# A change to a kernel

A Trainium2 kernel in raw Bass. Each change is traced through the code before it is run; then its result is given, and at the end why.

## The inputs

From the reference program:

~~~python
kernel_name = 'mk_seq_preln_d1_jaxref_r4_5a07e1'
~~~

The reference program's inputs, by name, type and shape:

~~~text
L0_attn_x: float32 [8, 1024, 256]
L0_attn_W_q: float32 [256, 256]
L0_attn_W_k: float32 [256, 256]
L0_attn_W_v: float32 [256, 256]
L0_attn_W_o: float32 [256, 256]
L0_attn_log_c: float32 []
L0_attn_beta: float32 []
L0_attn_attention_bias: float32 []
L0_ffn_kernel: bfloat16 [256, 256]
L0_ffn_input_scale: float32 [1]
L0_ffn_kernel_scale: float32 [1]
L0_ffn_bias: bfloat16 [256]
~~~

## The kernel

This version passes the check below. Parts that the changes do not touch are left out, as marked.

~~~python
import math
from contextlib import ExitStack
import concourse.bass as bass
from concourse import mybir
ALU = mybir.AluOpType
ACT = mybir.ActivationFunctionType
AX = mybir.AxisListType
F32 = mybir.dt.float32
BF16 = mybir.dt.bfloat16
I32 = mybir.dt.int32
P = 128
ACT_SET = "natural_log_exp_and_others"
EPS = 1e-5
# ... lines 14 to 17 left out
B, S, D = 8, 1024, 256
H, DH = 16, 16
HG, HPG = 4, 4
GT = 4
GTOK = GT * P
NG = B * S // GTOK
KT = S // P
RD = 18
RU = 19
HB = 32
# ... lines 28 to 30 left out
STEPS = HG * KT
N = NG * STEPS
UNIT = 4
RING = 4
# ... lines 35 to 37 left out
PROJECT_SLOTS = 35
# ... lines 39 to 68 left out
def hold(eng, passed):
    eng.sem_inc(passed, 1)
def _sb(nc, ctx, name, shape, dt=F32):
    return ctx.enter_context(nc.sbuf_tensor(name, shape, dt))
def _sem(nc, ctx, name):
    return ctx.enter_context(nc.semaphore(name))
def emit_setup(nc, g):
    with ExitStack() as ctx:
        def sb(name, shape, dt=F32):
            return _sb(nc, ctx, name, shape, dt)
# ... lines 79 to 86 left out
        w_in, s_in, k_in = (_sem(nc, ctx, n) for n in ("w_in", "s_in", "k_in"))
        consts, wt_ps, sc_ps, wt_done = (_sem(nc, ctx, n) for n in ("consts", "wt_ps", "sc_ps", "wt_done"))
        v_steps, a_steps, to_act, to_dve, g_steps = (
            _sem(nc, ctx, n) for n in ("v_steps", "a_steps", "to_act", "to_dve", "g_steps"))
        with nc.Block() as block:
# ... lines 92 to 100 left out
            def _(pool):
# ... lines 102 to 104 left out
                step.mark(pool.memset(g.sel[:, :], 0.0))
# ... lines 106 to 111 left out
                for h in range(HPG):
                    ins = pool.affine_select(out=g.sel[:, :], in_=g.sel[:, :], compare_op=ALU.not_equal, fill=1.0,
                                             base=-(HB * h + RU - 1), pattern=[[0, P]], channel_multiplier=1)
                    if h < HPG - 1:
# ... lines 116 to 119 left out
            def _(pe):
                pe.wait_ge(consts, 5)
                pe.wait_ge(s_in, 16 * 6)
                pe.matmul(g.ps[:, 0, 0:5], ones_r[:, :], srow[:, 0:5], start=True, stop=True).then_inc(sc_ps, 1)
                pe.matmul(g.ps[:, 1, 0:D], ones_rb[:, :], brow[:, :], start=True, stop=True).then_inc(sc_ps, 1)
                pe.wait_ge(w_in, 16 * 4)
                for k in range(4):
                    for oc in range(2):
                        for dc in range(2):
                            ins = pe.transpose(g.ps[:, 2 + k, dc * D + oc * P:dc * D + oc * P + P],
# ... lines 130 to 132 left out
            def _(act):
# ... lines 134 to 139 left out
                act.activation(t[:, 10:12], t[:, 8:10], ACT.Ln, bias=1.0).then_inc(to_dve, 1)
                do(2, t[:, 12:13], g.C_SP, ACT.Ln)
                act.wait_ge(to_dve, 3)
                act.activation(t[:, 13:14], t[:, 12:13], ACT.Exp, scale=0.5).then_inc(to_dve, 1)
                do(3, t[:, 16:17], t[:, 15:16], ACT.Ln, bias=1.0)
                act.activation(t[:, 17:18], t[:, 15:16], ACT.Ln, scale=-1.0, bias=1.0).then_inc(to_dve, 1)
                act.activation(g.EAB, t[:, 18:19], ACT.Exp).then_inc(to_dve, 1)
                for k in range(4):
                    act.wait_ge(wt_ps, k + 1)
                    dst = g.wT[:, :, k * D:(k + 1) * D] if k < 3 else g.woT[:, :, :]
                    act.activation(dst, g.ps[:, 2 + k, :].rearrange("p (c o) -> p c o", c=2),
                                   ACT.Copy).then_inc(wt_done, 1)
            @block.vector
            def _(v):
                step = Steps(v, v_steps, 0)
                v.wait_ge(sc_ps, 2)
                step(v.tensor_copy(t[:, 0:5], g.ps[:, 0, 0:5]))
                v.tensor_copy(g.bias_b[:, :], g.ps[:, 1, 0:D])
# ... lines 158 to 172 left out
                step(v.tensor_scalar(t[:, 14:15], g.ISQC, -EPS, None, ALU.add))
# ... lines 174 to 203 left out
def at(table, slot, half):
    return [key for key, where in table.items() if where == (slot, half) or (half, where) == (1, (slot, BOTH))]
def begun(table, slot):
    return [key for key, where in table.items() if where == (slot, BOTH)]
# ... lines 208 to 210 left out
def project_stage(nc, ctx, g, a, uses):
    def sb(name, shape, dt=F32):
        return _sb(nc, ctx, name, shape, dt)
# ... lines 214 to 216 left out
    xnT = sb("xnT", [P, 2, GTOK])
# ... lines 218 to 222 left out
    rows = sb("rows", [P, 2, GT, H, HB])
# ... lines 224 to 227 left out
    (x_in, xn_rdy, n_rdy, e_rdy, v_rdy, rows_rdy, amax_rdy, amax_r_rdy, d_steps, o_steps) = (
        _sem(nc, ctx, "pr_" + n) for n in (
# ... lines 230 to 238 left out
    def sync(sp, n, k):
        if k == 0 and n == 0:
            sp.dma_start(xt[:, :, :], g.x_g[0]).then_inc(x_in, 16)
        if k == 6 and n + 1 < NG:
            sp.wait_ge(a.b7_filled, uses.after(("X", n, 1)))
            sp.dma_start(xt[:, :, :], g.x_g[n + 1]).then_inc(x_in, 16)
        if k == 34:
            b, u = n // 2, n % 2
            toks = slice(u * GTOK, (u + 1) * GTOK)
            kts = slice(u * GT, (u + 1) * GT)
            sp.wait_ge(a.b7_copied, uses.after(("R", n, 7)))
            sp.dma_start(g.q_d[b, :, :, toks], a.q_T[:, n % 3]).then_inc(a.stored, 16)
            sp.dma_start(g.k_d[b, :, :, toks], a.k_T[:, b % 2, :, toks]).then_inc(a.stored, 16)
            sp.wait_ge(v_rdy, 2 * n + 2)
            sp.dma_start(g.v_d[b, :, kts, :], a.vals[:, b % 2, kts].rearrange("p k c r -> p k (c r)")).then_inc(
                a.stored, 16)
            sp.wait_ge(rows_rdy, 2 * n + 2)
            sp.dma_start(g.rk_d[b, :, :, kts], a.rk[:, b % 2, :, kts]).then_inc(a.stored, 16)
    def tensor(pe, n, key, part=None):
        kind, i = key
        bank = g.ps[:, 7, :]
        if part != 1:
            if uses.before((kind, n, i)):
                pe.wait_ge(a.b7_copied, uses.before((kind, n, i)))
            if kind == "X" and i == 0:
                pe.wait_ge(xn_rdy, n + 1)
            if kind == "R" and i % HG == 0:
                pe.wait_ge(rows_rdy, 2 * n + i // HG + 1)
# ... lines 267 to 269 left out
        elif kind == "M":
# ... lines 271 to 274 left out
        elif kind == "R":
            qk, hg = i // HG, i % HG
            for t in halves(part, range(GT)):
                ins = pe.transpose(bank[:, t * P:(t + 1) * P],
                                   rows[:, qk, t, hg * HPG:(hg + 1) * HPG, :].rearrange("p h r -> p (h r)"),
                                   g.ident[:, :])
        elif i == 0:
# ... lines 282 to 286 left out
        if part != 0:
            ins.then_inc(a.b7_filled, 1)
    def copy(v, n, key):
        kind, i = key
        b, u = n // 2, n % 2
        bank = g.ps[:, 7, :]
        v.wait_ge(a.b7_filled, uses.after((kind, n, i)))
        if kind == "X":
            v.tensor_copy(xnT[:, i, :], bank).then_inc(a.b7_copied, 1)
        elif kind == "M":
            t, half = i // 2, i % 2
            v.tensor_copy(qkv[:, t, 24 * half:24 * (half + 1), :].rearrange("p h d -> p (h d)"),
                          bank[:, 0:384]).then_inc(a.b7_copied, 1)
        elif kind == "R":
            qk, hg = i // HG, i % HG
            if i == 0 and n >= 3:
                v.wait_ge(a.pv_done, STEPS * (n - 2))
                v.wait_ge(a.stored, 64 * n)
            if qk == 0:
                v.tensor_copy(a.q_T[:, n % 3, hg, :], bank).then_inc(a.b7_copied, 1)
            else:
                v.tensor_copy(a.k_T[:, b % 2, hg, u * GTOK:(u + 1) * GTOK], bank).then_inc(a.b7_copied, 1)
        elif i == 0:
            v.tensor_reduce(amax_r[:, :], bank[0:2 * H, 0:P], AX.X, ALU.max).then_inc(amax_r_rdy, 1)
            v.wait_ge(amax_r_rdy, n + 1)
            v.sem_inc(a.b7_copied, 1)
        else:
# ... lines 314 to 316 left out
            v.sem_inc(a.b7_copied, 1)
# ... lines 318 to 320 left out
            for j, (uq, uk) in enumerate(pairs):
                step.mark(v.tensor_reduce(prod[:, j, 0:HG], prod[:, j, :].rearrange("p (g h) -> p g h", g=HG), AX.X,
                                          ALU.max))
            step.settle()
            for j, (uq, uk) in enumerate(pairs):
                o = ((2 * b + uq) * 2 + uk) * HG
                step.mark(v.tensor_scalar(a.opens[:, o:o + HG], prod[:, j, 0:HG], EPS, None, ALU.is_gt))
            step.settle()
            assert step.n == (4 if u == 0 else 10)
            v.sem_inc(a.open_rdy, 1)
    def scalar(act, n, k):
        if k == 19:
            act.wait_ge(n_rdy, n + 1)
            act.activation(e[:, :, :], nrm[:, :, :], ACT.Exp, scale=g.M2SC).then_inc(e_rdy, 1)
    def vector(v, n, k):
        b, u = n // 2, n % 2
        step = Steps(v, d_steps, 3 + PER * n + sum(count for slot, count in OWN.items() if slot < k))
        yqk, ssqk = y[:, :, 0:2 * H], ss[:, :, 0:2 * H]
        if k == 0:
# ... lines 340 to 346 left out
            step(v.tensor_scalar(veps[:, :], mv[:, :, 1], EPS, None, ALU.add))
# ... lines 348 to 355 left out
        if k in (9, 11, 13, 16):
            t = {9: 0, 11: 1, 13: 2, 16: 3}[k]
            v.wait_ge(a.b7_copied, uses.after(("M", n, 2 * t + 1)))
# ... lines 359 to 361 left out
            if t == GT - 1:
                step(v.tensor_scalar(ss[:, :, :], ss[:, :, :], EPS * EPS, None, ALU.max))
# ... lines 364 to 369 left out
        if k == 19:
            step(v.tensor_scalar(vg[:, :, :], y[:, :, 2 * H:], g.ZS, 1.0, ALU.mult, ALU.min))
            step(v.tensor_scalar(vg[:, :, :], vg[:, :, :], g.EAB, None, ALU.mult))
            if b >= 2:
                v.wait_ge(a.pv_done, 2 * STEPS * (b - 1))
                v.wait_ge(a.stored, 64 * n)
            for odd in range(2):
                v.tensor_tensor(a.vals[:, b % 2, u * GT:(u + 1) * GT, :, VW * odd:VW * odd + DH],
                                qkv[:, :, 2 * H + odd::2, :],
                                vg[:, :, odd::2].unsqueeze(3).broadcast_to([P, GT, H // 2, DH]),
# ... lines 380 to 394 left out
        if k == 22:
            if n >= 4:
                v.wait_ge(a.stored, 64 * n)
# ... lines 398 to 402 left out
        if k == 23:
            for qk in range(2):
                v.tensor_tensor(rows[:, qk, :, :, 0:DH], qkv[:, :, qk * H:(qk + 1) * H, :],
                                f[:, :, qk * H:(qk + 1) * H].unsqueeze(3).broadcast_to([P, GT, H, DH]),
# ... lines 407 to 412 left out
def finish_stage(nc, ctx, g, prefix, on, b7_filled, b7_copied, uses):
    def sb(name, shape, dt=F32):
        return _sb(nc, ctx, prefix + name, shape, dt)
# ... lines 416 to 418 left out
    ocT = sb("ocT", [P, 2, GTOK])
# ... lines 420 to 427 left out
    (f_in, oc_rdy, xq_rdy, yb_rdy, res_rdy, res_out, steps_v) = (_sem(nc, ctx, prefix + n) for n in (
        "in", "oc", "xq", "yb", "res", "out", "steps_v"))
    psb = g.ps[:, 7, :].bitcast(BF16)
# ... lines 431 to 440 left out
    def tensor(pe, n, key, part=None):
        kind, i = key
        bank = g.ps[:, 7, :]
        if part != 1:
            if uses.before((kind, n, i)):
                pe.wait_ge(b7_copied, uses.before((kind, n, i)))
# ... lines 447 to 454 left out
        elif kind == "W":
# ... lines 456 to 460 left out
        elif kind == "Q":
            for dc in halves(part, range(2)):
                for t in range(GT):
                    ins = pe.transpose(psb[:, dc * GTOK + t * P:dc * GTOK + (t + 1) * P],
# ... lines 465 to 471 left out
        if part != 0:
            ins.then_inc(b7_filled, 1)
    def copy(v, n, key):
        kind, i = key
        bank = g.ps[:, 7, :]
        v.wait_ge(b7_filled, uses.after((kind, n, i)))
        two = slice(2 * i, 2 * i + 2)
        if kind == "T":
            v.tensor_copy(ocT[:, i, :], bank).then_inc(b7_copied, 1)
        elif kind == "W":
# ... lines 482 to 484 left out
                    v.wait_ge(res_out, 16 * n)
            v.tensor_tensor(x1[:, two, :].rearrange("p t d -> p (t d)"),
                            xt[:, two, :].rearrange("p t d -> p (t d)"), bank, ALU.add).then_inc(b7_copied, 1)
        elif kind == "Q":
            v.tensor_copy(xqT[:, :, :], psb.rearrange("p (c n) -> p c n", c=2)).then_inc(b7_copied, 1)
        else:
            v.tensor_scalar(yb[:, two, :].rearrange("p t d -> p (t d)"), bank, g.S_OUT, None,
                            ALU.mult).then_inc(b7_copied, 1)
    def vector(v, n, k, on_rdy=None):
        step = Steps(v, steps_v, PER * n + sum(count for slot, count in OWN.items() if slot < k))
        if k == 3:
            if on_rdy is not None:
                v.wait_ge(*on_rdy)
            step(v.tensor_tensor(sq[:, :, :, :], on[:, :, :, :], on[:, :, :, :], ALU.mult))
        if k == 4:
            step(v.tensor_reduce(ss[:, :, :], sq[:, :, :, :], AX.X, ALU.add))
            step(v.tensor_scalar(ss[:, :, :], ss[:, :, :], EPS * EPS, None, ALU.max))
        if k == 6:
            root_guess(v, step, ss[:, :, :], y[:, :, :])
            newton(v, step, ss[:, :, :], y[:, :, :], y2[:, :, :], 3)
            step(v.tensor_scalar(y[:, :, :], y[:, :, :], g.ZS, 1.0, ALU.mult, ALU.min))
        if k == 8:
            v.tensor_tensor(scaled[:, :, :, :].rearrange("p t h d -> p (t h) d"),
                            on[:, :, :, :].rearrange("p t h d -> p (t h) d"),
                            y[:, :, :].rearrange("p t h -> p (t h)").unsqueeze(2).broadcast_to([P, GT * H, DH]),
                            ALU.mult).then_inc(oc_rdy, 1)
        if k == 20:
            v.wait_ge(b7_copied, uses.after(("W", n, 1)))
            for t in range(GT):
                step.mark(v.bn_stats(stats[:, t, :], x1[:, t, :]))
            step.settle()
            for t in range(GT):
                step.mark(v.bn_aggr(mv[:, t, :], stats[:, t, :]))
            step.settle()
            step(v.tensor_scalar(veps[:, :], mv[:, :, 1], EPS, None, ALU.add))
        if k == 21:
            root_guess(v, step, veps[:, :], rstd[:, :])
            newton(v, step, veps[:, :], rstd[:, :], rtmp[:, :], 3)
        if k == 22:
            for t in range(GT):
                step.mark(v.tensor_scalar(xb[:, t, :], x1[:, t, :], mv[:, t, 0:1], rstd[:, t:t + 1],
                                          ALU.subtract, ALU.mult))
            step.settle()
        if k == 23:
            step(v.tensor_scalar(vf, xb[:, :, :].rearrange("p t d -> p (t d)"), g.INV_SIN, None, ALU.mult))
            step(v.tensor_scalar(sp1.bitcast(I32), vf.bitcast(I32), 0x7F800000, None, ALU.bitwise_and))
        if k == 24:
            step(v.tensor_scalar(sp1, sp1, 2.0 ** -6, 1.5 * 2.0 ** 20, ALU.max, ALU.mult))
            step(v.tensor_tensor(sp2, vf, sp1, ALU.add))
        if k == 25:
            v.tensor_tensor(xq[:, :, :].rearrange("p t d -> p (t d)"), sp2, sp1, ALU.subtract).then_inc(xq_rdy, 1)
        if k == 27:
            step(v.tensor_reduce(rmax[:, :], xt[:, :, :], AX.X, ALU.max, apply_absolute_value=True))
            step(v.tensor_scalar(rmax[:, :], rmax[:, :], FLT_MAX / 464.001, 0.0, ALU.mult, ALU.mult))
        if k == 32:
            v.wait_ge(b7_copied, uses.after(("Y", n, 1)))
            step(v.tensor_tensor(yb[:, :, :], yb[:, :, :], g.bias_b[:, :].unsqueeze(1).broadcast_to([P, GT, D]),
                                 ALU.add))
            for t in range(GT):
                ins = v.scalar_tensor_tensor(x1[:, t, :], yb[:, t, :], rmax[:, t:t + 1], x1[:, t, :],
                                             ALU.add, ALU.add)
            ins.then_inc(res_rdy, 1)
        assert step.n == OWN.get(k, 0), (k, step.n)
    p = Shared()
    p.sync, p.tensor, p.copy, p.vector, p.stored, p.oc_rdy = sync, tensor, copy, vector, res_out, oc_rdy
    return p
def emit_layer(nc, g):
    with ExitStack() as ctx:
        def sb(name, shape, dt=F32):
            return _sb(nc, ctx, name, shape, dt)
        a = Shared()
        a.q_T = sb("q_T", [P, 3, HG, GTOK])
        a.k_T = sb("k_T", [P, 2, HG, S])
        a.vals = sb("vals", [P, 2, KT, H // 2, PW])
        a.rk = sb("rk", [P, 2, H, KT])
        a.opens = sb("opens", [1, NG * 2 * HG], I32)
        rqb = sb("rqb", [P, HPG, GTOK])
        U = sb("U", [P, RING, HPG, GTOK])
        OTs = sb("OTs", [P, GTOK])
        den = sb("den", [P, GT * HPG])
# ... lines 565 to 577 stand in the diff
            if s % KT == SUM_STEPS % KT and half == 0:
                x = HG * G + (s - SUM_STEPS) // KT
                if 0 <= x < NG * HG and G < NG:
                    found.append(("S", x // HG, x % HG))
            found += [(kind, n, i) for n, k in finished(G, s) for kind, i in at(FINISH_USES, k, half)]
            found += [(kind, n, i) for n, k in projected(G, s) for kind, i in at(PROJECT_USES, k, half)]
            return found
        def projected(G, s):
            return [(n, k) for n, k in ((G + 2, s + EARLY), (G + 3, s + EARLY - STEPS))
                    if n < NG and 0 <= k < PROJECT_SLOTS]
        def finished(G, s):
            return [(n, k) for n, k in ((G - 2, s + STEPS), (G - 1, s)) if n >= 0 and 0 <= k < FINISH_SLOTS]
        LEAD = PROJECT_LAG + PROJECT_SLOTS
        LAGS = 0, PROJECT_LAG, LEAD - EARLY
        def before_steps(k):
            return [(n, k - lag) for n, lag in enumerate(LAGS) if 0 <= k - lag < PROJECT_SLOTS]
        def use_before_steps(k, half):
            return [(kind, n, i) for n, slot in before_steps(k) for kind, i in at(PROJECT_USES, slot, half)]
        uses = Uses()
        for k in range(LEAD):
            for half in range(2):
                for key in use_before_steps(k, half):
                    uses.add(key)
        first_use = {}
        for n in range(N):
            first_use[n] = len(uses.place)
            for half in range(2):
                for key in in_step(n // STEPS, n % STEPS, half):
                    uses.add(key)
        LAST = NG - 1
        after = [(n, k) for s in range(FINISH_SLOTS) for n, k in ((LAST - 1, s + STEPS), (LAST, s))
                 if k < FINISH_SLOTS]
        tail = [(kind, n, i) for n, k in after for half in range(2) for kind, i in at(FINISH_USES, k, half)]
        tail.insert(0, ("S", LAST, HG - 1))
        for key in tail:
            uses.add(key)
        project = project_stage(nc, ctx, g, a, uses)
        finish = finish_stage(nc, ctx, g, "fi_", on, a.b7_filled, a.b7_copied, uses)
        def split(n):
            return n // STEPS, (n % STEPS) // KT, n % KT
        def banks(n):
            return (2 if n % 2 else 0), 1
        def place(n, h):
            return (h + 2) % HPG if n % 2 else h
        def chunk(n):
            return g.ps[:, 2 * (n % 2):2 * (n % 2) + 4, :].rearrange("p b n -> p (b n)")
        def opened(n):
            G, hg, kt = split(n)
            return (G * 2 + kt // UNIT) * HG + hg
        def flags_of(n):
            G, hg, kt = split(n)
            return max(G, 2 * (G // 2) + kt // UNIT) + 1
# ... lines 630 to 640 stand in the diff
                        project.sync(sp, m, k)
                for m, k in after:
                    finish.sync(sp, m, k)
                sp.wait_ge(a.stored, 64 * NG)
                sp.wait_ge(finish.stored, 16 * NG)
            @block.tensor
            def _(pe):
                def distances(n, second):
                    if n >= N:
                        return
                    G, hg, kt = split(n)
                    b, pair = G // 2, banks(n)[second]
                    if not second:
# ... lines 654 to 662 stand in the diff
                                        a.q_T[HB * h:HB * h + RD, G % 3, hg, :], start=True, stop=True)
                    if second:
                        ins.then_inc(d_rdy, 1)
                def values(n):
                    G, hg, kt = split(n)
                    b = G // 2
                    pe.wait_ge(exp_done, n + 1)
                    pe.wait_ge(project.v_rdy, 2 * (2 * b + kt // 4 + 1))
                    if kt == 0 and n >= KT:
                        pe.wait_ge(ot_done, n // KT)
                    for h in range(HPG):
                        ins = pe.matmul(g.ps[HB * h:HB * h + VW, 6, :], a.vals[:, b % 2, kt, (hg * HPG + h) // 2, DH * (h % 2):DH * (h % 2) + VW],
                                        U[:, n % RING, place(n, h), :], start=kt == 0, stop=kt == KT - 1)
                    ins.then_inc(pv_done, 1)
                def turn_sums(G, hg):
                    x = HG * G + hg
                    pe.wait_ge(a.b7_copied, uses.before(("S", G, hg)))
                    pe.wait_ge(ot_done, x + 1)
                    for t in range(GT):
                        ins = pe.transpose(g.ps[:, 7, t * P:(t + 1) * P], OTs[:, t * P:(t + 1) * P], g.ident[:, :])
                    ins.then_inc(a.b7_filled, 1)
                def use(kind, n, i, part=None):
                    if kind == "S":
                        turn_sums(n, i)
                    elif (kind, i) in FINISH_USES:
                        finish.tensor(pe, n, (kind, i), part)
                    else:
                        project.tensor(pe, n, (kind, i), part)
# ... lines 691 to 713 stand in the diff
                            use(*key)
                distances(0, 0)
                distances(0, 1)
# ... lines 717 to 724 stand in the diff
                    both = [(kind, m, i) for m, k in projected(G, s) for kind, i in begun(PROJECT_USES, k)]
                    both += [(kind, m, i) for m, k in finished(G, s) for kind, i in begun(FINISH_USES, k)]
                    for key in in_step(G, s, 0):
                        use(*key)
                    for key in both:
                        use(*key, 0)
                    unused = not in_step(G, s, 0) + in_step(G, s, 1)
                    if unused:
                        keep_busy(first_use[n])
                    if n >= 1:
                        values(n - 1)
                    for key in in_step(G, s, 1):
                        use(*key, 1 if key in both else None)
                    if unused:
                        keep_busy(first_use[n])
                values(N - 1)
                for key in tail:
                    use(*key)
                pe.wait_ge(max_steps, 4)
                pe.wait_ge(a.b7_copied, len(uses.place))
                pe.matmul(g.ps[0:1, 7, 0:1], red[:, 0:1], ones_c[:, :], start=True, stop=True).then_inc(flag_ps, 1)
            @block.scalar
            def _(act):
# ... lines 748 to 770 stand in the diff
                for k in range(LEAD):
                    for n, slot in before_steps(k):
                        project.scalar(act, n, slot)
                for n0 in range(0, N, UNIT):
                    o = opened(n0)
                    act.wait_ge(a.open_rdy, flags_of(n0))
                    hold(act, passed_act)
                    is_open = act.value_load(a.opens[0:1, o:o + 1], min_val=0, max_val=1)
                    with act.If(is_open > 0):
# ... lines 780 to 786 stand in the diff
                v.memset(a.vals[:, :, :, :, DH:VW], 0.0).then_inc(zeroed, 1)
                v.wait_ge(zeroed, 1)
                for kt in range(KT):
                    for half in range(2):
                        ones = a.vals[half * 64:half * 64 + 64, :, kt, :, DH + 2 * kt + half]
# ... lines 792 to 798 stand in the diff
                    for h in range(HPG):
                        ins = v.tensor_scalar(U[:, n % RING, place(n, h), :], rqb[:, h, :],
# ... lines 801 to 818 stand in the diff
                        v.wait_ge(a.b7_filled, uses.after(("S", (x - 1) // HG, (x - 1) % HG)))
                    v.tensor_copy(OTs[:, :], g.ps[:, 6, :]).then_inc(ot_done, 1)
                def normalise(G, hg):
                    x = HG * G + hg
                    step = Steps(v, sum_steps, 2 * x)
                    pairs = g.ps[:, 7, :].rearrange("p (a r) -> p a r", r=2 * VW)
                    sums = pairs[:, :, DH:DH + 2 * NS].rearrange("p a (b r) -> p a b r", b=2)
                    v.wait_ge(a.b7_filled, uses.after(("S", G, hg)))
                    step(v.tensor_reduce(den[:, :].rearrange("p (a b) -> p a b", b=2), sums, AX.X, ALU.add))
                    v.tensor_reduce(cm[:, x:x + 1], pairs[:, :, DH:DH + 2 * NS], AX.XY, ALU.max)
                    step(v.reciprocal(den[:, :], den[:, :]))
                    for odd in range(2):
                        v.tensor_tensor(on[:, :, hg * HPG + odd:(hg + 1) * HPG:2, :],
                                        pairs[:, :, odd * (2 * VW - DH):odd * (2 * VW - DH) + DH].rearrange(
                                            "p (t c) r -> p t c r", t=GT),
                                        den[:, odd::2].rearrange("p (t c) -> p t c", t=GT).unsqueeze(3).broadcast_to(
                                            [P, GT, HPG // 2, DH]), ALU.mult).then_inc(on_done, 1)
                    v.wait_ge(on_done, 2 * x + 2)
                    v.sem_inc(a.b7_copied, 1)
                def copy(kind, n, i):
                    if kind == "S":
                        normalise(n, i)
                    elif (kind, i) in FINISH_USES:
                        finish.copy(v, n, (kind, i))
                    else:
                        project.copy(v, n, (kind, i))
                def unit(n0, is_open):
                    for n in range(n0, n0 + UNIT):
# ... lines 847 to 852 stand in the diff
                            copy_sums(n // KT - 1)
                        for key in in_step(G, s, 1):
                            copy(*key)
                        for m, k in finished(G, s):
                            finish.vector(v, m, k)
                        for m, k in projected(G, s):
                            project.vector(v, m, k)
                for k in range(LEAD):
                    for half in range(2):
                        for key in use_before_steps(k, half):
                            copy(*key)
                    for n, slot in before_steps(k):
                        project.vector(v, n, slot)
                for n0 in range(0, N, UNIT):
                    o = opened(n0)
                    v.wait_ge(a.open_rdy, flags_of(n0))
# ... lines 869 to 882 stand in the diff
                for m, k in after:
                    for half in range(2):
                        for kind, i in at(FINISH_USES, k, half):
                            copy(kind, m, i)
                    finish.vector(v, m, k)
                v.wait_ge(past_rdy, 1)
                v.tensor_scalar(red[:, 1:2], g.NEGB, -EXPONENT_MAX / THETA_MAX, None, ALU.is_lt).then_inc(max_steps, 1)
                v.tensor_reduce(red[:, 0:1], cm[:, :], AX.X, ALU.max).then_inc(max_steps, 1)
                v.wait_ge(max_steps, 2)
                v.tensor_scalar(red[:, 0:1], red[:, 0:1], past[:, :], None, ALU.is_gt).then_inc(max_steps, 1)
                v.wait_ge(max_steps, 3)
                v.tensor_tensor(red[:, 0:1], red[:, 0:1], red[:, 1:2], ALU.add).then_inc(max_steps, 1)
                v.wait_ge(flag_ps, 1)
                v.tensor_copy(g.flag[:, :], g.ps[0:1, 7, 0:1]).then_inc(max_steps, 1)
def emit_general(nc, g):
    with ExitStack() as ctx:
        def sb(name, shape, dt=F32):
            return _sb(nc, ctx, name, shape, dt)
        Qs, Ks = sb("Qs", [HB, P]), sb("Ks", [HB, S])
        Vs, Rs = sb("Vs", [P, KT, DH + 1]), sb("Rs", [P, KT])
        ones_s, diag = sb("ones_s", [P, P]), sb("diag", [P, KT, P])
        rqc, least, shift = sb("rqc", [P, 1]), sb("least", [P, 1]), sb("shift", [P, 1])
        X, Z, T = sb("X", [P, S]), sb("Z", [P, S]), sb("T", [P, S])
        WT = sb("WT", [P, KT, P])
        Og, rsum = sb("Og", [P, DH]), sb("rsum", [P, 1])
        gin, p_rdy, v_rdy, a_rdy, gout = (_sem(nc, ctx, "ge_" + n) for n in ("in", "p_rdy", "v_rdy", "a_rdy", "out"))
        passed_sp = _sem(nc, ctx, "ge_passed_sp")
        gv, ga, ga_ones = (_sem(nc, ctx, "ge_" + n) for n in ("v_steps", "a_steps", "ones"))
        GIN = 16 * 4
        def steps(eng, body, stored=None):
            needed = eng.value_load(g.flag[0:1, 0:1], min_val=0, max_val=2 * P)
            with eng.If(needed > 0):
                with eng.Fori(0, B) as b:
                    with eng.Fori(0, HG) as hg:
                        with eng.Fori(0, HPG // 2) as c:
                            with eng.Fori(0, 2) as odd:
                                with eng.Fori(0, KT) as t:
                                    body(b, hg, c, odd, t, (((b * HG + hg) * 2 + c) * 2 + odd) * KT + t)
                if stored is not None:
                    eng.wait_ge(stored, 16 * (B * H * KT + 1))
        with nc.Block() as block:
            @block.sync
            def _(sp):
                def body(b, hg, c, odd, t, n):
                    sp.wait_ge(gout, 16 * (n + 1))
                    hold(sp, passed_sp)
                    sp.dma_start(Qs[0:RU, :], g.q_d[bass.ds(b, 1), bass.ds((c * 2 + odd) * HB, RU), bass.ds(hg, 1),
                                                    bass.ds(t * P, P)].rearrange("a r c s -> (a r) (c s)")).then_inc(gin, 16)
                    sp.dma_start(Ks[0:RU, :], g.k_d[bass.ds(b, 1), bass.ds((c * 2 + odd) * HB, RU), bass.ds(hg, 1), :].rearrange(
                        "a r c s -> (a r) (c s)")).then_inc(gin, 16)
                    sp.dma_start(Vs[:, :, 0:DH], g.v_d[bass.ds(b, 1), :, :, bass.ds((hg * 2 + c) * PW + odd * VW, DH)].rearrange(
                        "a p k d -> (a p) k d")).then_inc(gin, 16)
                    sp.dma_start(Rs[:, :], g.rk_d[bass.ds(b, 1), :, bass.ds((hg * 2 + c) * 2 + odd, 1), :].rearrange(
                        "a p d k -> (a p) (d k)")).then_inc(gin, 16)
                    sp.wait_ge(v_rdy, 8 * n + 8)
                    hold(sp, passed_sp)
                    sp.dma_start(g.o_d[bass.ds(b, 1), bass.ds(t, 1), :, bass.ds(((hg * 2 + c) * 2 + odd) * DH, DH)].rearrange(
                        "a c p d -> (a c p) d"), Og[:, :]).then_inc(gout, 16)
                sp.sem_inc(gout, 16)
                steps(sp, body, gout)
            @block.tensor
            def _(pe):
                def body(b, hg, c, odd, t, n):
                    pe.wait_ge(gin, GIN * (n + 1))
                    pe.wait_ge(v_rdy, 8 * n + 1)
                    for half in range(2):
                        ks = slice(half * 512, (half + 1) * 512)
                        pe.matmul(g.ps[:, half, :], Qs[0:RD, :], Ks[0:RD, ks], start=True, stop=True)
                        pe.matmul(g.ps[:, 2 + half, :], ones_s[:, :],
                                  diag[:, 4 * half:4 * half + 4, :].rearrange("p k q -> p (k q)"),
                                  start=True, stop=True)
                    pe.matmul(g.ps[:, 4, 0:1], Qs[0:RU, :], g.sel[0:RU, 0:1], start=True, stop=True).then_inc(p_rdy, 1)
                    pe.wait_ge(a_rdy, 3 * n + 3)
                    for k in range(KT):
                        ins = pe.transpose(g.ps[:, 5 + k // 4, (k % 4) * P:(k % 4 + 1) * P], Z[:, k * P:(k + 1) * P],
                                           g.ident[:, :])
                    ins.then_inc(p_rdy, 1)
                    pe.wait_ge(v_rdy, 8 * n + 7)
                    for k in range(KT):
                        ins = pe.matmul(g.ps[:, 7, 0:DH + 1], WT[:, k, :], Vs[:, k, :], start=k == 0, stop=k == KT - 1)
# ... lines 963 to 965 left out
            def _(act):
                act.preload_act_table_set(ACT_SET)
                def body(b, hg, c, odd, t, n):
                    act.wait_ge(v_rdy, 8 * n + 4)
                    act.activation(T[:, :], Z[:, :], ACT.Ln).then_inc(ga, 1)
                    act.wait_ge(ga, n + 1)
                    act.activation(Z[:, :], T[:, :], ACT.Exp, scale=0.5).then_inc(a_rdy, 1)
                    act.wait_ge(v_rdy, 8 * n + 5)
                    act.activation(X[:, :], T[:, :], ACT.Ln).then_inc(a_rdy, 1)
                    act.wait_ge(v_rdy, 8 * n + 6)
                    act.wait_ge(a_rdy, 3 * n + 2)
                    act.activation(Z[:, :], X[:, :], ACT.Exp, scale=g.NEGB, bias=shift[:, :]).then_inc(a_rdy, 1)
                steps(act, body)
            @block.vector
            def _(v):
# ... lines 981 to 985 left out
                def body(b, hg, c, odd, t, n):
                    step = Steps(v, gv, 7 * n)
                    v.wait_ge(gin, GIN * (n + 1))
                    for k in range(KT):
# ... lines 990 to 992 left out
                    v.tensor_copy(rqc[:, :], g.ps[:, 4, 0:1]).then_inc(v_rdy, 1)
                    v.wait_ge(v_rdy, 8 * n + 2)
                    step(v.tensor_scalar(T[:, :], g.ps[:, 2:4, :].rearrange("p a k -> p (a k)"), rqc[:, :], 1.0 / EPS,
                                         ALU.mult, ALU.min))
                    step(v.tensor_tensor(T[:, :], T[:, :], g.ps[:, 0:2, :].rearrange("p a k -> p (a k)"), ALU.mult))
                    step(v.tensor_scalar(X[:, :], T[:, :], -2.0, 1.0, ALU.mult, ALU.add))
                    v.tensor_scalar(X[:, :], X[:, :], 1.0 + EPS, None, ALU.max).then_inc(v_rdy, 1)
# ... lines 1000 to 1007 left out
                    v.sem_inc(v_rdy, 1)
                    v.wait_ge(p_rdy, 3 * n + 2)
                    v.tensor_copy(WT[:, :, :].rearrange("p k q -> p (k q)"),
                                  g.ps[:, 5:7, :].rearrange("p a k -> p (a k)")).then_inc(v_rdy, 1)
                    v.wait_ge(p_rdy, 3 * n + 3)
                    step(v.reciprocal(rsum[:, :], g.ps[:, 7, DH:DH + 1]))
                    v.tensor_scalar(Og[:, :], g.ps[:, 7, 0:DH], rsum[:, :], None, ALU.mult).then_inc(v_rdy, 1)
                steps(v, body)
def emit_finish_again(nc, g):
    with ExitStack() as ctx:
        b7_filled, b7_copied, o_in = (_sem(nc, ctx, "rf_" + n) for n in ("filled", "copied", "o_in"))
        on = _sb(nc, ctx, "rf_on", [P, GT, H, DH])
# ... lines 1020 to 1025 left out
        finish = finish_stage(nc, ctx, g, "rf_", on, b7_filled, b7_copied, uses)
        def groups(eng, group):
            needed = eng.value_load(g.flag[0:1, 0:1], min_val=0, max_val=2 * P)
            with eng.If(needed > 0):
                for n in range(NG):
                    group(n)
                if eng is nc.sync:
                    eng.wait_ge(finish.stored, 16 * NG)
# ... lines 1034 to 1061 left out
def layer_kernel(nc, x, W_q, W_k, W_v, W_o, log_c, beta, attention_bias, ffn_w, input_scale, kernel_scale,
# ... lines 1063 to 1069 left out
    g.q_d = nc.dram_tensor("q_scratch", [B, P, HG, S], F32, kind="Internal").ap()
    g.k_d = nc.dram_tensor("k_scratch", [B, P, HG, S], F32, kind="Internal").ap()
    g.v_d = nc.dram_tensor("v_scratch", [B, P, KT, H // 2 * PW], F32, kind="Internal").ap()
    g.rk_d = nc.dram_tensor("rk_scratch", [B, P, H, KT], F32, kind="Internal").ap()
    g.o_d = nc.dram_tensor("o_scratch", [B, KT, P, D], F32, kind="Internal").ap()
    with ExitStack() as root:
        def sb(name, shape, dt=F32):
            return root.enter_context(nc.sbuf_tensor(name, shape, dt))
        g.ident = sb("ident", [P, P])
        g.ident_b = sb("ident_b", [P, P], BF16)
        g.sel = sb("sel", [P, P])
# ... lines 1081 to 1085 left out
        g.ps = root.enter_context(nc.psum_tensor("ps", [P, 8, 512], F32))
# ... lines 1087 to 1112 left out
~~~

## The check

Each version is built for the chip and then run in the instruction-level simulator with its race detector on. The run must end, and the outputs must be finite and agree with the reference within bounds. A version can fail by a data race, a semaphore race, a deadlock, NaN or inf, wrong values, a read of memory that it has not written, or a refusal by the build. The simulator fills memory that was never written with NaN and refuses most reads of bytes that still belong to an earlier tile. The race detector takes semaphore waits and drains, with what follows from them, as order. Queue order serves between TensorE's matmuls and transposes, except in the row-tile case below; on another engine it does not order a compute instruction's write after an earlier compute instruction's read, whatever the distance. It also counts as data races, when nothing orders them, two engines on one PSUM bank and 32-partition quadrant, reads included; two matmuls from different row tiles of one tiling mode into one bank and quadrant; and two Pool instructions in which different Q7 cores both read or both write the same 16 partitions, the cores being counted from each operand's start partition. A wait on an engine's compute instruction covers its earlier compute instructions. Most reads of SBUF or PSUM bytes last written under another tensor's name are refused, padding included.

## Change 1, to the kernel above

~~~diff
--- before.py
+++ after.py
@@ -565,13 +565,13 @@
         on = sb("on", [P, GT, H, DH])
         cm = sb("cm", [P, NG * HG])
         past, red, ones_c = sb("past", [P, 1]), sb("red", [P, 2]), sb("ones_c", [P, 1])
-        names = ("d_rdy", "ln_done", "exp_done", "pv_done", "ot_done", "on_done", "zeroed", "open_rdy", "b7_filled",
-                 "b7_copied", "stored", "bc_rdy", "rqb_rdy", "m_rdy", "clamped", "past_rdy", "sum_steps", "max_steps",
-                 "flag_ps")
-        (d_rdy, ln_done, exp_done, a.pv_done, ot_done, on_done, zeroed, a.open_rdy, a.b7_filled, a.b7_copied,
-         a.stored, bc_rdy, rqb_rdy, m_rdy, clamped, past_rdy, sum_steps, max_steps, flag_ps) = (
+        names = ("d_rdy", "freed", "exp_done", "pv_done", "ot_done", "on_done", "zeroed", "open_rdy", "b7_filled",
+                 "b7_copied", "stored", "m_rdy", "past_rdy", "sum_steps", "max_steps",
+                 "flag_ps", "ln_open", "rqb_in")
+        (d_rdy, freed, exp_done, a.pv_done, ot_done, on_done, zeroed, a.open_rdy, a.b7_filled, a.b7_copied,
+         a.stored, m_rdy, past_rdy, sum_steps, max_steps, flag_ps, ln_open, rqb_in) = (
             _sem(nc, ctx, "at_" + n) for n in names)
-        passed_v, passed_pe, passed_act = (_sem(nc, ctx, "at_passed_" + n) for n in ("v", "pe", "act"))
+        passed_v, passed_act = (_sem(nc, ctx, "at_passed_" + n) for n in ("v", "act"))
         pv_done = a.pv_done
         def in_step(G, s, half):
             found = []
@@ -630,11 +630,25 @@
         with nc.Block() as block:
             @block.sync
             def _(sp):
+                def load_rq(x):
+                    G, hg = x // HG, x % HG
+                    b, u = G // 2, G % 2
+                    if hg == 0:
+                        sp.wait_ge(a.stored, 64 * (G + 1))
+                    if x:
+                        sp.wait_ge(m_rdy, KT * x)
+                        sp.wait_ge(rqb_in, 16 * x)
+                    rq = g.q_d[b, RU - 1::HB, hg, u * GTOK:(u + 1) * GTOK]
+                    sp.dma_start(rqb[:, :, :], rq.unsqueeze(0).broadcast_to([P, HPG, GTOK])).then_inc(rqb_in, 16)
                 for k in range(LEAD):
                     for n, slot in before_steps(k):
                         project.sync(sp, n, slot)
+                        if (n, slot) == (0, PROJECT_SLOTS - 1):
+                            load_rq(0)
                 for n in range(N):
                     G, s = n // STEPS, n % STEPS
+                    if n % KT == UNIT and n + KT < N:
+                        load_rq(n // KT + 1)
                     for m, k in finished(G, s):
                         finish.sync(sp, m, k)
                     for m, k in projected(G, s):
@@ -654,9 +668,9 @@
                         pe.wait_ge(a.b7_copied, uses.after(("R", G, hg)))
                         pe.wait_ge(a.b7_copied, uses.after(("R", 2 * b + kt // 4, HG + hg)))
                     if second and n >= 1:
-                        pe.wait_ge(ln_done, n)
+                        pe.wait_ge(freed, n)
                     if not second and n >= 2:
-                        pe.wait_ge(ln_done, n - 1)
+                        pe.wait_ge(freed, n - 1)
                     for i in range(2):
                         h = 2 * second + i
                         ins = pe.matmul(g.ps[:, 2 * pair + i, :], a.k_T[HB * h:HB * h + RD, b % 2, hg, kt * P:(kt + 1) * P],
@@ -691,23 +705,6 @@
                 def keep_busy(used):
                     pe.wait_ge(a.b7_copied, used)
                     pe.matmul(g.ps[:, 7, 0:D], g.ident[:, :], g.woT[:, 0, :], start=True, stop=True)
-                def spread_rq(n):
-                    G, hg, kt = split(n)
-                    o, m = opened(n), HPG * (n // UNIT)
-                    pe.wait_ge(a.open_rdy, flags_of(n))
-                    hold(pe, passed_pe)
-                    is_open = pe.value_load(a.opens[0:1, o:o + 1], min_val=0, max_val=1)
-                    with pe.If(is_open > 0):
-                        pe.wait_ge(a.b7_copied, first_use[n])
-                        for h in range(HPG):
-                            if m + h:
-                                pe.wait_ge(rqb_rdy, m + h)
-                            pe.matmul(g.ps[:, 7, :], g.sel[HB * h:HB * h + RU, :], a.q_T[HB * h:HB * h + RU, G % 3, hg, :],
-                                      start=True, stop=True).then_inc(bc_rdy, 1)
-                        pe.wait_ge(rqb_rdy, m + HPG)
-                        hold(pe, passed_pe)
-                    with pe.Else():
-                        pe.sem_inc(bc_rdy, HPG)
                 for k in range(LEAD):
                     for half in range(2):
                         for key in use_before_steps(k, half):
@@ -717,8 +714,6 @@
                 distances(1, 0)
                 for n in range(N):
                     G, s = n // STEPS, n % STEPS
-                    if n % UNIT == 0:
-                        spread_rq(n)
                     if n + 1 < N:
                         distances(n + 1, 1)
                     distances(n + 2, 0)
@@ -748,23 +743,33 @@
                 act.preload_act_table_set(ACT_SET)
                 def log(n, is_open):
                     if is_open:
-                        act.wait_ge(clamped, n + 1)
-                        act.activation(U[:, n % RING], U[:, n % RING], ACT.Ln, scale=-2.0, bias=1.0).then_inc(ln_done, 1)
+                        act.wait_ge(freed, n + 1)
+                        act.activation(U[:, n % RING], U[:, n % RING], ACT.Ln, scale=-2.0, bias=1.0).then_inc(ln_open, 1)
                     else:
                         act.wait_ge(d_rdy, n + 1)
                         if n >= RING:
                             act.wait_ge(pv_done, n - RING + 1)
                         act.activation(U[:, n % RING].rearrange("p b n -> p (b n)"), chunk(n), ACT.Ln,
-                                       scale=-2.0 / EPS, bias=1.0).then_inc(ln_done, 1)
-                def power(n):
-                    act.wait_ge(ln_done, n + 1)
+                                       scale=-2.0 / EPS, bias=1.0).then_inc(freed, 1)
+                def power(n, *logs):
+                    for done in logs:
+                        act.wait_ge(done, n + 1)
                     act.activation(U[:, n % RING], U[:, n % RING], ACT.Exp, scale=g.NEGB).then_inc(exp_done, 1)
                 def unit(n0, is_open):
+                    if is_open:
+                        if n0:
+                            power(n0 - 1, freed, ln_open)
+                    else:
+                        act.sem_inc(ln_open, UNIT)
                     for n in range(n0, n0 + UNIT):
                         G, s = n // STEPS, n % STEPS
+                        if is_open and n > n0:
+                            power(n - 1, ln_open)
                         log(n, is_open)
-                        if n >= 1:
-                            power(n - 1)
+                        if not is_open and n > n0:
+                            power(n - 1, freed)
+                        elif not is_open and n0:
+                            power(n0 - 1, freed, ln_open)
                         for m, k in projected(G, s):
                             project.scalar(act, m, k)
                 act.activation(past[:, :], g.NEGB, ACT.Exp, scale=math.log(2.0 * U_EXACT + 1.0)).then_inc(past_rdy, 1)
@@ -780,7 +785,7 @@
                         unit(n0, True)
                     with act.Else():
                         unit(n0, False)
-                power(N - 1)
+                power(N - 1, freed, ln_open)
             @block.vector
             def _(v):
                 v.memset(ones_c[:, :], 1.0)
@@ -792,7 +797,7 @@
                         v.tensor_scalar(ones, ones, g.EAB[half * 64:half * 64 + 64], None, ALU.add).then_inc(zeroed, 1)
                 v.wait_ge(zeroed, 1 + NS)
                 project.start_vector(v)
-                def clamp(n):
+                def bound(n):
                     G, hg, kt = split(n)
                     if n >= RING:
                         v.wait_ge(pv_done, n - RING + 1)
@@ -801,18 +806,11 @@
                                               a.rk[:, (G // 2) % 2, hg * HPG + h, kt:kt + 1],
                                               1.0 / EPS, ALU.mult, ALU.min)
                     ins.then_inc(m_rdy, 1)
+                def clamp(n):
                     v.wait_ge(m_rdy, n + 1)
                     v.wait_ge(d_rdy, n + 1)
                     all4 = U[:, n % RING].rearrange("p b n -> p (b n)")
-                    v.tensor_tensor(all4, all4, chunk(n), ALU.mult).then_inc(clamped, 1)
-                def copy_rq(n):
-                    m = HPG * (n // UNIT)
-                    if n:
-                        v.wait_ge(clamped, n)
-                    for h in range(HPG):
-                        v.wait_ge(bc_rdy, m + h + 1)
-                        v.tensor_copy(rqb[:, h, :], g.ps[:, 7, :]).then_inc(rqb_rdy, 1)
-                    v.wait_ge(rqb_rdy, m + HPG)
+                    v.tensor_tensor(all4, all4, chunk(n), ALU.mult).then_inc(freed, 1)
                 def copy_sums(x):
                     v.wait_ge(pv_done, KT * (x + 1))
                     if x >= 1:
@@ -847,6 +845,8 @@
                         G, s = n // STEPS, n % STEPS
                         if is_open:
                             clamp(n)
+                            if n + 1 < n0 + UNIT:
+                                bound(n + 1)
                         for key in in_step(G, s, 0):
                             copy(*key)
                         if n % KT == 0 and n >= KT:
@@ -869,14 +869,11 @@
                     hold(v, passed_v)
                     is_open = v.value_load(a.opens[0:1, o:o + 1], min_val=0, max_val=1)
                     with v.If(is_open > 0):
-                        copy_rq(n0)
+                        v.wait_ge(rqb_in, 16 * (n0 // KT + 1))
+                        bound(n0)
                         unit(n0, True)
                     with v.Else():
-                        if n0:
-                            v.wait_ge(clamped, n0)
-                        v.sem_inc(rqb_rdy, HPG)
                         v.sem_inc(m_rdy, UNIT)
-                        v.sem_inc(clamped, UNIT)
                         unit(n0, False)
                 copy_sums(NG * HG - 1)
                 normalise(LAST, HG - 1)
~~~

### Trace

1. Hunks in order.
 - Names: `clamped`, `ln_done`, `bc_rdy`, `rqb_rdy` and `passed_pe` go; `freed`, `ln_open` and `rqb_in` come.
 - Sync: `load_rq(x)` fills `rqb` [128,4,512] from `g.q_d`, once per head group (64 loads).
 - Tensor: `distances` waits on `freed`; `spread_rq`, with its bank 7 matmuls and its branch, goes.
 - Scalar: `log` increments `ln_open` (open) or `freed` (closed); `power` takes a list of semaphores; the closed unit does `act.sem_inc(ln_open, UNIT)`.
 - Vector: `clamp` splits into `bound` and `clamp`; `copy_rq` goes; the open branch waits on `rqb_in`; the closed branch keeps only `v.sem_inc(m_rdy, UNIT)`.

2. Operands of the load. `g.q_d[b, RU - 1::HB, hg, ...]` takes rows 18, 50, 82, 114: four, matching HPG. The set-up fills `g.sel` at `HB * h + RU - 1`, so these are the rows that the old matmul picked. The source becomes [128,4,512] with step 0 on the partition dimension; a source may repeat. Runs are 2 KiB, 512 in all, spread over 16 queues. It is a legal HBM to SBUF copy, and `rqb` keeps its name and shape.

3. Load counts. N = 16*32 = 512, and `n % KT == UNIT and n + KT < N` gives n = 4, 12, ..., 500, so x = 1..63; x = 0 is loaded in the lead-in after group 0's stores. The open branch waits for `16 * (n0 // KT + 1)`: 16 for n0 = 0 and 4, 32 for n0 = 8, 1024 for n0 = 508. One load is in flight at a time because of `sp.wait_ge(rqb_in, 16 * x)`, so partial counts cannot mix.

4. Can a load overwrite `rqb` still being read? Load x waits `m_rdy >= 8x`. Open `bound(n)` increments on its last instruction, which covers the earlier heads. Closed units add 4 by `sem_inc`, but `clamp` has already waited `m_rdy >= n + 1` for every earlier bound, so no bound is in flight then. Both readers and writer are held.

5. Can SP stand in the way? At n = 8j+4 SP waits for m_rdy 8j+8. In an open unit the last `bound` is issued during Vector step 8j+6, so Vector must pass steps 8j+4, 8j+5 and the clamp of 8j+6 without an SP transfer placed at or after SP step 8j+4. Input x is issued at slot 6 and used a group later at slot 0; stores at slot 34 are awaited much later. `finish.sync` is left out, so its loads cannot be placed. No printed line makes a cycle.

6. Stored data. For hg == 0 the wait is `64 * (G + 1)`. Load 4 (G = 1, at n = 28) waits for 128. Could group 2's stores add to that count first? They issue in G = 0 at step 34 - EARLY, and `EARLY` is left out. For group 3 on, `copy` at R0 waits `a.stored, 64 * n`, and the store waits on R7, so older groups have landed before newer stores are issued. Group 2 has no such wait. With EARLY of 7 or more its four stores can be in flight with group 1's at the wait, and 128 could be met by a mixture; with 3 to 6 they are issued after it on SP. The Trainium skill's DMA page warns of exactly such a shared count. The printed lines do not decide.

7. Is `freed` safe with two engines incrementing? Closed `log(n)` waits `d_rdy >= n + 1`; that matmul waited `freed >= n` in `distances(n, 1)`. Open `clamp(n)` waits on d_rdy too. Each increment is thus ordered after all earlier ones. The first trips: distances(0), freed 1 by step 0, distances(1, second) waits 1, then freed 2. Bank reuse: chunk(n) takes banks 0-3 or 2-5; the first half waits `freed >= n - 1`, the second `freed >= n`, and the last PSUM reader is clamp or closed Ln, which increments it. Ordered.

8. The Exp's source. Open: `power(n-1, ln_open)` waits for that Ln. Closed: `power(n-1, freed)` waits for the closed Ln. At a unit's border both are awaited: from closed to open, freed = n0 means the closed Ln ended.

9. From open to closed: `act.sem_inc(ln_open, UNIT)` is issued with Ln(n0-1) perhaps unfinished. ln_open may stand at n0-1, become n0+3, and pass the wait for n0. The removed Vector branch did `v.wait_ge(clamped, n0)` before its `sem_inc`; the new Scalar branch has no such wait. By the Trainium skill's PSUM page, a sequencer increment is not a completion signal. Against this: both increments come from Scalar, and the check lets a wait on an engine's instruction cover its earlier ones. The branch must also be taken in that order; `opens` depends on inputs not printed. If every unit goes the same way, the place is never met.

10. Removed waits. PE lost `open_rdy` and `first_use[n]`; the former guarded its flag read, the latter bank 7, which `keep_busy` and `use` guard themselves. Distances keep their R waits. Vector lost `clamped, n0` before `m_rdy`; step 4 closes that. `copy_rq`'s bank 7 reads are gone with their writers.

11. `bound(n + 1)` writes U slot (n+1)%4 after `pv_done >= n-2`. For n = 6: pv_done 4, the value matmul of step 3, issued in PE step 4. d_rdy 7, which clamp(6) awaited, was issued in PE step 5. No cycle. RAW into clamp is held by `m_rdy`.

12. End: if the last units are closed, nobody waits for load 63.

13. Ranking: no fault is certain on the printed lines. Two possible semaphore races remain, the stored count for load 4 and the `ln_open` increment after an open unit; the first hangs on `EARLY`, the second on mixed flags and on the kind of `sem_inc`. The riskiest new access, the DMA into `rqb`, is closed by `sp.wait_ge(m_rdy, KT * x)` and `v.wait_ge(rqb_in, ...)`. A narrow pass is forecast; failing that, a semaphore race.

Verdict before the run: it passes the check (chance of passing: 54 in 100).

### Result

The version failed with a data race.

~~~text
RaceCondition: Single-core race (core 0)
READ(U) without proper synchronization with prior op WRITE(U) which is Activation instruction #354, but this READ is only synchronized with Activation instructions through #352.
Prior Instruction I-12920 : ACT Activation wait:S[at_freed]>=168 out=[dt.float32@U_set+6144:[[8192, 128], [1, 2048]]] in=[dt.float32@U_set+6144:[[8192, 128], [1, 2048]], 1, -2, 0] func=ActivationFunctionType.Ln  update:S[at_ln_open]++1
Current Instruction I-12982 : ACT Activation wait:S[at_ln_open]>=168 out=[dt.float32@U_set+6144:[[8192, 128], [1, 2048]]] in=[dt.float32@U_set+6144:[[8192, 128], [1, 2048]], 0, dt.float32@sc_set+4:[[16, 128], [1, 1]], 0] func=ActivationFunctionType.Exp  update:S[at_exp_done]++1
~~~

## Trying a fix

Step 9 found this: the prior instruction is the open `Ln` of n = 167 (`at_freed` >= 168), the current one its `Exp`, and `act.sem_inc(ln_open, UNIT)` at n0 = 168 lifts 167 to 171. The increment must wait for that `Ln`. Step 12's unawaited last load also gets a wait.

~~~diff
--- before.py
+++ after.py
@@ -656,4 +656,5 @@
                 for m, k in after:
                     finish.sync(sp, m, k)
+                sp.wait_ge(rqb_in, 16 * NG * HG)
                 sp.wait_ge(a.stored, 64 * NG)
                 sp.wait_ge(finish.stored, 16 * NG)
@@ -761,4 +762,6 @@
                             power(n0 - 1, freed, ln_open)
                     else:
+                        if n0:
+                            act.wait_ge(ln_open, n0)
                         act.sem_inc(ln_open, UNIT)
                     for n in range(n0, n0 + UNIT):
~~~

With `ln_open` at n0 before the closed unit adds four, the border `Exp` can pass only after the open `Ln`. After a closed unit the count already stands at n0, so the wait passes. The last `Ln` needs only the clamp, so no cycle arises. The 64 loads total 1024, which is `16 * NG * HG`. The remaining risk is a hidden fault past n = 168 or in a left-out line; the shared `stored` count at load 4 raised no message earlier. Chance of passing: 85 in 100.

The patched version passed the check.

The pass confirms that the early increment was the fault; the patched version was not run on a chip. The second hunk, `act.wait_ge(ln_open, n0)`, cures it and gives up one overlap: at a border from open to closed, Scalar issues the closed `Ln` only after the open one has completed. No run tested the first hunk, the wait for `rqb_in`, alone; an open unit of the last head group already waits for load 63.

## Why change 1 failed

The rule is the check's: semaphore waits make order, Scalar's queue does not. As step 9 said, a sequencer increment with no covering wait or drain before it does not signal completion. Before the change `ln_done` protected the Exp, since only the Ln instructions of both branches incremented it. Chip harm is unclear: the closed Ln stands between the two, and the skill's stale-read measurements cover Vector mainly, with a ScalarE accumulator case.

The trace in hindsight. Step 9 found the place and the right count (n0-1 to n0+3), then set it aside: "both increments come from Scalar, and the check lets a wait on an engine's instruction cover its earlier ones". That assumed the `sem_inc` carries the completion of the Ln ahead of it, although the same step had just said that it does not. The two-way branch on `is_open` for every unit made mixed order something to provide for.

Step 8 closed too soon: "At a unit's border both are awaited" holds only if the `ln_open` count is exact. Step 9's comparison with the removed `v.wait_ge(clamped, n0)` was apt: that wait kept the same kind of padding from running ahead of the real increments. Step 13 then named a semaphore race; the consequence on U is a data race.

Step 6's suspicion about `a.stored` applies equally to the patched version, whose lines there are unchanged. The check raised no message there, but with `EARLY` left out the printed lines do not show whether group 2's stores can be in flight at that wait.

To carry over. When one completion semaphore is split by branch and the other branch pads it with a bulk `sem_inc`, add the padding to the lowest count possible at that point and see whether a later wait passes with the real producer still unfinished.
